# A change to a kernel

A Trainium2 kernel in raw Bass. Each change is traced through the code before it is run; then its result is given, and at the end why.

## The inputs

From the reference program:

~~~python
kernel_name = 'mk_gnn_resnorm_d4_gnn_r32_20a787'
~~~

The reference program's inputs, by name, type and shape:

~~~text
x: float32 [6250, 64]
src: int32 [100000]
dst: int32 [100000]
edge_attr_32: float32 [100000, 32]
edge_type_2: int32 [100000]
L0_gnn_relation_emb: float32 [2, 64]
L0_gnn_att_w: float32 [128, 1]
L0_gnn_att_b: float32 [1]
L0_gnn_W_w: float32 [64, 64]
L0_gnn_W_b: float32 [64]
L1_gnn_W_std: float32 [64, 64]
L1_gnn_a_src_std: float32 [64]
L1_gnn_a_dst_std: float32 [64]
L1_gnn_b_std: float32 [64]
L1_gnn_W_skip: float32 [128, 64]
L1_gnn_a_src_skip: float32 [64]
L1_gnn_a_dst_skip: float32 [64]
L1_gnn_b_skip: float32 [64]
L2_gnn_Wq: float32 [64, 64]
L2_gnn_bq: float32 [64]
L2_gnn_Wk: float32 [64, 64]
L2_gnn_bk: float32 [64]
L2_gnn_Wf: float32 [64, 64]
L2_gnn_bf: float32 [64]
L3_gnn_Wq: float32 [3, 64, 64]
L3_gnn_Wk: float32 [3, 64, 64]
L3_gnn_Wv: float32 [3, 64, 64]
L3_gnn_Wo: float32 [3, 64, 64]
L3_gnn_We: float32 [3, 32, 4]
L3_gnn_Wem: float32 [3, 160, 32]
L3_gnn_bem: float32 [3, 32]
L3_gnn_gn: float32 [3, 64]
L3_gnn_bn: float32 [3, 64]
L3_gnn_ge: float32 [3, 32]
L3_gnn_be: float32 [3, 32]
~~~

## The kernel

This version passes the check below. Parts that the changes do not touch are left out, as marked.

~~~python
from contextlib import ExitStack, contextmanager
import math
import numpy as np
import concourse.bass as bass
from concourse import mybir
F32 = mybir.dt.float32
I32 = mybir.dt.int32
BF16 = mybir.dt.bfloat16
ALU = mybir.AluOpType
ACT = mybir.ActivationFunctionType
AX = mybir.AxisListType
P = 128
N, E, D, DE, NH = 6250, 100000, 64, 32, 4
C = -(-N // P)
NP = P * C
K = 28
CHUNKS = 28
KT = K * CHUNKS
EP = P * KT
LOOPS = CHUNKS // 2
BIG = 1.0e30
REP = 4
ACC_ROWS = 2 * NP + P
E_ROWS = EP + 1 + P
B_ROWS = EP + NP
assert EP >= E and NP > N and KT % K == 0
class Link:
    def __init__(self, eng, sem, base=0):
        self.eng, self.sem, self.base, self.n = eng, sem, base, 0
    def __call__(self, ins):
        self.n += 1
        ins.then_inc(self.sem, 1)
        self.eng.wait_ge(self.sem, self.base + self.n)
def scratch(nc, name, shape, dtype=F32):
    return nc.sbuf_tensor(f"{name}_{nc.next_id()}", shape, dtype)
class Signals(dict):
    def __init__(self, nc, ctx, prefix, names, pairs):
        self.all = []
        for n in names.split():
            self[n] = ctx.enter_context(nc.semaphore(prefix + n))
            self.all.append(self[n])
        for n in pairs.split():
            self[n] = [ctx.enter_context(nc.semaphore(f"{prefix}{n}{i}")) for i in range(2)]
            self.all += self[n]
def words(shapes):
    return sum(math.prod(shape[1:]) for shape in shapes.values())
# ... lines 47 to 59 left out
def runs(numbers):
    out = []
    for n in sorted(numbers):
        if out and n == out[-1][1] + 1:
            out[-1][1] = n
        else:
            out.append([n, n])
    return out
class Phase:
    def __init__(self, nc, ctx):
        self.nc, self.ctx, self.opened, self.sems = nc, ctx, ExitStack(), []
    def signals(self, names, pairs="", prefix=""):
        made = Signals(self.nc, self.ctx, prefix, names, pairs)
        self.sems += made.all
        return made
    def sbuf(self, name, shape, dtype=F32):
        return self.ctx.enter_context(scratch(self.nc, name, shape, dtype))
    def shared(self, name, first, then):
        piece = self.sbuf(name, [P, max(words(first), words(then))])
        return views(piece, first), views(piece, then)
    def psum(self, name, shape):
        return self.ctx.enter_context(self.nc.psum_tensor(f"{name}_{self.nc.next_id()}", shape, F32))
    def block(self, drained=True):
        return self.opened.enter_context(self.nc.Block(no_gpsimd_drain=not drained))
@contextmanager
def phase(nc):
    with ExitStack() as ctx:
        s = Phase(nc, ctx)
        with s.opened:
            yield s
        with nc.Block(no_gpsimd_drain=True) as block:
            @block.gpsimd
            def _(gp):
                gp.dma_reset()
                for first, last in runs(h.num for h in s.sems):
                    gp.sem_clear(range(first, last + 1))
def node_rows(dram):
    return dram.rearrange("(c p) w -> p c w", p=P)
def table_rows(dram):
    return dram.rearrange("(p c) w -> p c w", p=P)
def edge_rows(dram):
    return dram[0:EP, :].rearrange("(p k) w -> p k w", p=P)
def edge_rows_after(dram, n):
    return dram[n:EP + n, :].rearrange("(p k) w -> p k w", p=P)
def offset(ap):
    return bass.IndirectOffsetOnAxis(ap=ap, axis=0)
def bc(ap, n):
    return ap.unsqueeze(len(ap.shape)).to_broadcast([*ap.shape, n])
def mid(ap, n):
    return ap.unsqueeze(1).to_broadcast([ap.shape[0], n, ap.shape[1]])
def flat(ap):
    return ap.rearrange("p a b -> p (a b)")
MASK_ROWS = 16
def mask_rows(bank):
    return bank[:, 0:MASK_ROWS * K].rearrange("p (f k) -> p f k", k=K)
def start_tiles():
    work = {n: [P, KT + 2] for n in ("dst_i", "dst_f", "lo_i", "lo_f", "hi_f", "src_i", "typ_i", "work", "kpos")}
    halves = dict(lo_hot=[P, 2, P, K // 2], hi_hot=[P, 2, C, K // 2], iota_w=[P, P, K // 2])
    later = dict(earlier=[P, K, P], sums=[P, 2, K, D])
    return (work, later), (halves, dict(pairs=[P, 2, K, P]))
def start(nc, g, a):
    with phase(nc) as ph:
        tables, hots = start_tiles()
        work, later = ph.shared("work", *tables)
        halves, pairs = ph.shared("hots", *hots)
        later.update(pairs)
        later["b_rows"] = ph.sbuf("b_rows", [P, 2, K, D])[:]
        banks = ph.psum("banks", [P, 8, 512])[:]
        ph.now = ph.block(drained=False)
        ready = prepare(nc, g, a, ph, banks, work, halves, later["b_rows"])
        layer0_edges(nc, g, a, ph, banks, later, ready)
def prepare(nc, g, a, ph, banks, tiles, halves, b_rows):
# ... lines 132 to 151 left out
    bnd = ph.sbuf("bnd", [P, 8])
    set_i = ph.sbuf("set_i", [P, STEPS, PICKED], I32)
    set_f = ph.sbuf("set_f", [P, STEPS, PICKED])
    picked = ph.sbuf("picked", [P, 2, STEPS, PICKED])
    set_row = ph.sbuf("set_row", [P, STEPS + 1, PICKED])
    turned_keys = ph.sbuf("turned_keys", [(STEPS + 1) * PICKED, P])
    gat_wT = ph.sbuf("gat_wT", [D, D + 2 * D])
    gat_a = ph.sbuf("gat_a", [D, 4])
    ps_hist, ps_cum, ps_tot, ps_w = (banks[:, i] for i in range(2, 6))
    ps_turn = ps_cum[0:(STEPS + 1) * PICKED, 128:256]
    block = ph.now
    LOADS = 7
# ... lines 164 to 202 left out
    def _(gp):
        gp.iota(iota_i[:], [[1, P]], base=0, channel_multiplier=0).then_inc(s["pool_link"], 1)
        gp.iota(pcol_i[:], [[0, 1]], base=0, channel_multiplier=1).then_inc(s["pool_link"], 1)
        gp.iota(ncol_i[:], [[P, C]], base=0, channel_multiplier=1).then_inc(s["pool_link"], 1)
        gp.iota(row_i[:], [[1, C]], base=0, channel_multiplier=C).then_inc(s["pool_link"], 1)
        gp.iota(kpos, [[1, KT]], base=0, channel_multiplier=KT).then_inc(s["pool_link"], 1)
        gp.wait_ge(s["dst_loaded"], 16)
        for k in range(K):
            gp.indirect_dma_start(b_rows[:, 0, k, :], None, g.d_x[:, :],
                                  offset(dst_i[:, 1 + k:2 + k])).then_inc(s["first_rows"], 16)
        gp.wait_ge(s["first_rows"], 16 * K)
    @block.vector
    def _(v):
# ... lines 216 to 219 left out
        nc.vector.memset(zeros[:], 0.0).then_inc(s["zeros_set"], 1)
        v.wait_ge(s["pool_link"], 1)
        link(nc.vector.tensor_copy(g.iota[:], iota_i[:]))
        link(nc.vector.tensor_copy(iota_w[:], bc(g.iota[:], K)))
        v.wait_ge(s["dst_loaded"], 16)
        link(nc.vector.tensor_copy(dst_f[:], dst_i[:]))
        link(nc.vector.tensor_scalar(lo_i[:], dst_i[:, 1:KT + 1], P - 1, None, ALU.bitwise_and))
        link(nc.vector.tensor_copy(lo_f[:], lo_i[:]))
        link(nc.vector.tensor_tensor(hi_f[:], dst_f[:, 1:KT + 1], lo_f[:], ALU.subtract))
        nc.vector.tensor_copy(lo_b[:], lo_f[:])
        link(nc.vector.tensor_scalar(hi_b[:], hi_f[:], 1.0 / P, None, ALU.mult))
        link(nc.vector.memset(g.seed[:], 0.0))
        with v.Fori(0, LOOPS) as t:
            for b in range(2):
                cols = bass.ds((2 * t + b) * K, K)
                v.wait_ge(s["onehot_used"][b], t + 1)
                nc.vector.tensor_tensor(lo_hot[:, b], iota_w[:], mid(lo_b[:, cols], P), ALU.is_equal)
                nc.vector.tensor_tensor(hi_hot[:, b], iota_w[:, 0:C, :], mid(hi_b[:, cols], C),
                                        ALU.is_equal).then_inc(s["onehot_ready"][b], 1)
        link(nc.vector.memset(g.ones[:], 1.0))
        v.wait_ge(s["pool_link"], 5)
        link(nc.vector.tensor_copy(g.pcol[:], pcol_i[:]))
        link(nc.vector.tensor_copy(ncol[:], ncol_i[:]))
        link(nc.vector.tensor_scalar(g.ident[:], g.iota[:], g.pcol[:, 0:1], None, ALU.is_equal))
        link(nc.vector.tensor_scalar(g.before[:], g.iota[:], g.pcol[:, 0:1], None, ALU.is_gt))
        link(nc.vector.tensor_scalar(g.after[:], g.iota[:], g.pcol[:, 0:1], None, ALU.is_lt))
        link(nc.vector.memset(g.same[:, KT:], 0.0))
        link(nc.vector.tensor_tensor(g.same[:, 0:KT], dst_f[:, 1:KT + 1], dst_f[:, 0:KT], ALU.is_equal))
        v.wait_ge(s["hist_done"], 1)
        link(nc.vector.tensor_copy(count[:], ps_hist[:, 0:C]))
        nc.vector.tensor_copy(sums[:, 0], count[:]).then_inc(s["ready"], 1)
        link(nc.vector.tensor_scalar(nonempty[:], count[:], 0.0, None, ALU.is_gt))
        v.wait_ge(s["pe_done"], 1)
        link(nc.vector.tensor_copy(sums[:, 1], ps_tot[:, 0:C]))
        link(nc.vector.tensor_tensor_scan(sums[:, 2], g.ones[:, 0:C], sums[:, 1], 0.0,
                                          ALU.mult, ALU.add))
        link(nc.vector.tensor_tensor(sums[:, 2], sums[:, 2], sums[:, 1], ALU.subtract))
        link(nc.vector.tensor_tensor(sums[:, 3], sums[:, 2], ps_cum[:, 0:C], ALU.add))
        link(nc.vector.tensor_tensor(sums[:, 1], sums[:, 3], count[:], ALU.add))
        link(nc.vector.tensor_scalar(ncol[:], ncol[:], float(EP), None, ALU.add))
        link(nc.vector.tensor_tensor(sums[:, 3], sums[:, 3], ncol[:], ALU.subtract))
        link(nc.vector.tensor_tensor(sums[:, 3], sums[:, 3], nonempty[:], ALU.mult))
        link(nc.vector.tensor_tensor(sums[:, 3], sums[:, 3], ncol[:], ALU.add))
        nc.vector.tensor_copy(g.idx_first[:], sums[:, 3]).then_inc(s["firsts_ready"], 1)
        link(nc.vector.tensor_scalar(sums[:, 1], sums[:, 1], -1.0 - EP, None, ALU.add))
        link(nc.vector.tensor_tensor(sums[:, 1], sums[:, 1], nonempty[:], ALU.mult))
        link(nc.vector.tensor_scalar(sums[:, 1], sums[:, 1], float(EP), None, ALU.add))
        link(nc.vector.tensor_copy(g.idx_last[:], sums[:, 1]))
        def table_row(out, ids, lo, lo_f, hi_f):
            link(nc.vector.tensor_scalar(lo, ids, P - 1, None, ALU.bitwise_and))
            link(nc.vector.tensor_tensor(hi_f, ids, lo, ALU.subtract))
            link(nc.vector.tensor_scalar(lo_f, lo, float(C), None, ALU.mult))
            link(nc.vector.scalar_tensor_tensor(out, hi_f, 1.0 / P, lo_f, ALU.mult, ALU.add))
        v.wait_ge(s["loaded"], 16 * LOADS)
        table_row(g.src[:, 0:KT], src_i[:], lo_i[:], lo_f[:], hi_f[:])
        link(nc.vector.memset(g.src[:, KT:], 0))
        link(nc.vector.memset(set_row[:, STEPS:, :], 0.0))
        for part, ids in enumerate((hi_f, lo_f)):
            nc.vector.tensor_copy(picked[:, part, 0:AHEAD, :], ids[:, K - PICKED * (AHEAD + 1):K - PICKED].rearrange(
                "p (c k) -> p c k", k=PICKED))
            link(nc.vector.tensor_copy(picked[:, part, AHEAD:, :], ids.rearrange("p (c k) -> p c k", k=K)[:, :, K - PICKED:]))
        link(nc.vector.tensor_scalar(set_i[:], picked[:, 0], 37.0 / P, None, ALU.mult))
        link(nc.vector.tensor_scalar(set_i[:], set_i[:], 8, None, ALU.logical_shift_right))
        link(nc.vector.tensor_scalar(set_f[:], set_i[:], float(SET), None, ALU.mult))
        link(nc.vector.scalar_tensor_tensor(g.in_set[:], picked[:, 0], 1.0 / P, set_f[:], ALU.mult, ALU.subtract))
        nc.vector.tensor_tensor(set_row[:, 0:STEPS, :], set_f[:], picked[:, 1], ALU.add).then_inc(s["keys_set"], 1)
        v.wait_ge(s["keys_set"], 1)
        v.wait_ge(s["keys_turned"], 1)
        nc.vector.tensor_copy(turned_keys[:], ps_turn).then_inc(s["keys_set"], 1)
        table_row(g.dst0[:], dst_i[:, 1:2], lo_i[:, 0:1], lo_f[:, 0:1], hi_f[:, 0:1])
        link(nc.vector.scalar_tensor_tensor(g.key[:], typ_i[:], float(NP), g.src[:, 0:KT], ALU.mult, ALU.add))
        link(nc.vector.tensor_copy(g.row[:], row_i[:]))
        link(nc.vector.tensor_scalar(g.cut[:], g.same[:, 0:KT], -1.0, BIG, ALU.add, ALU.mult))
        link(nc.vector.tensor_tensor(work[:], dst_f[:, 2:KT + 2], dst_f[:, 1:KT + 1], ALU.is_equal))
        link(nc.vector.scalar_tensor_tensor(work[:], work[:], 4.0 * EP, kpos[:], ALU.mult, ALU.add))
        link(nc.vector.tensor_reduce(bnd[:, 0:1], work[:], AX.X, ALU.min))
        link(nc.vector.tensor_scalar(bnd[:, 1:2], bnd[:, 0:1], 2.0 * EP, None, ALU.is_lt))
        link(nc.vector.tensor_tensor(bnd[:, 1:2], bnd[:, 1:2], g.same[:, 0:1], ALU.mult))
        link(nc.vector.tensor_scalar(bnd[:, 2:3], g.pcol[:], float(EP + 1), None, ALU.add))
        link(nc.vector.tensor_tensor(bnd[:, 3:4], bnd[:, 0:1], bnd[:, 2:3], ALU.subtract))
        link(nc.vector.tensor_tensor(bnd[:, 3:4], bnd[:, 3:4], bnd[:, 1:2], ALU.mult))
        link(nc.vector.tensor_tensor(bnd[:, 3:4], bnd[:, 3:4], bnd[:, 2:3], ALU.add))
        link(nc.vector.tensor_copy(g.idx_join[:], bnd[:, 3:4]))
        link(nc.vector.tensor_reduce(bnd[:, 4:5], g.same[:, 0:KT], AX.X, ALU.min))
        nc.vector.tensor_scalar(bnd[:, 5:6], bnd[:, 4:5], -1.0, BIG, ALU.add, ALU.mult).then_inc(s["ready"], 1)
        v.wait_ge(s["pe_done"], 2)
        link(nc.vector.tensor_copy(g.pass_cut[:], ps_tot[0:68, 128:256]))
        link(nc.vector.tensor_copy(g.gat_w[:, 0, D:D + 2], ps_w[:, 0:2]))
        link(nc.vector.tensor_copy(g.gat_w[0:D, 1, D:D + 2], ps_w[0:D, 2:4]))
    @block.tensor
    def _(pe):
        for b in range(2):
            pe.sem_inc(s["onehot_used"][b], 1)
        pe.wait_ge(s["dve_link"], 1)
        nc.tensor.matmul(ps_hist[:, 0:C], zero_hot[:], zero_hot[:, 0:C], start=True, stop=False)
        with pe.Fori(0, LOOPS) as t:
            for b in range(2):
                pe.wait_ge(s["onehot_ready"][b], t + 1)
                for k in range(K):
                    mm = nc.tensor.matmul(ps_hist[:, 0:C], lo_hot[:, b, :, k], hi_hot[:, b, :, k],
                                          start=False, stop=False)
                mm.then_inc(s["onehot_used"][b], 1)
        nc.tensor.matmul(ps_hist[:, 0:C], zero_hot[:], zero_hot[:, 0:C],
                         start=False, stop=True).then_inc(s["hist_done"], 1)
        pe.wait_ge(s["ready"], 1)
        nc.tensor.matmul(ps_cum[:, 0:C], g.before[:], sums[:, 0], start=True, stop=True)
        nc.tensor.matmul(ps_tot[:, 0:C], g.ones[:], sums[:, 0], start=True, stop=True).then_inc(s["pe_done"], 1)
        pe.wait_ge(s["keys_set"], 1)
        nc.tensor.transpose(ps_turn, flat(set_row[:]), g.ident[:]).then_inc(s["keys_turned"], 1)
        pe.wait_ge(s["loaded"], 16 * LOADS)
        pe.wait_ge(s["ready"], 2)
        nc.tensor.matmul(ps_tot[0:68, 128:256], bnd[:, 5:6].to_broadcast([P, 68]), g.ident[:],
                         start=True, stop=True)
        nc.tensor.matmul(ps_w[:, 0:2], gat_wT[:, 0:2 * D], gat_a[:, 0:2], start=True, stop=True)
        nc.tensor.matmul(ps_w[0:D, 2:4], gat_wT[:, 2 * D:], gat_a[:, 2:4],
                         start=True, stop=True).then_inc(s["pe_done"], 1)
    return s
def layer0_edges(nc, g, a, ph, banks, tiles, ready):
    BANK = 8
    SG = [(k, min(k + BANK, K)) for k in range(0, K, BANK)]
    KG = [(k, k + 4) for k in range(0, K, 4)]
    SG_BANKS = len(SG)
    SPREAD = [(f, f + MASK_ROWS) for f in range(0, D, MASK_ROWS)]
# ... lines 343 to 362 left out
    PER = K // REP
    LINKS = 6
    @block.sync
    def _(sp):
        sp.dma_start(relw[:], a["rel_rows"].partition_broadcast(P)).then_inc(s["loaded"], 16)
        sp.dma_start(att_b[:], a["att_b"].partition_broadcast(P)).then_inc(s["loaded"], 16)
        sp.wait_ge(s["x_spread"], 16 * C)
        with sp.Fori(0, LOOPS) as t:
            for b in range(2):
                cols = bass.ds((2 * t + b) * K, K)
                sp.wait_ge(s["b_turned"], 2 * t + b + 1)
                sp.dma_start(b_rows[:, 1 - b], edge_rows_after(g.d_b64, K)[:, cols, :]).then_inc(s["b_loaded"][1 - b], 16)
    @block.vector
    def _(v):
# ... lines 377 to 394 left out
        with v.Fori(0, LOOPS) as t:
            for b in range(2):
# ... lines 397 to 412 left out
                for f0, f1 in SPREAD:
                    part = flat(b_f[:, b, f0:f1, :])
                    last = nc.vector.tensor_tensor_scan(part, ps_same[b][:, 0:MASK_ROWS * K], part, 0.0,
                                                        ALU.mult, ALU.add)
                last.then_inc(s["spread_done"][b], 1)
# ... lines 418 to 458 left out
    def _(act):
        act.sem_inc(s["sums_copied"], 1)
        act.sem_inc(s["b_turned"], 1)
        def turn_b(chunk, b, loads):
            nc.scalar.copy(mask_rows(ps_same[b])[:, :, 1:], mid(g.same[:, bass.ds(chunk * K + 1, K - 1)], MASK_ROWS))
            act.wait_ge(s["b_loaded"][b], 16 * loads)
            nc.scalar.copy(b_f[:, b], b_rows[:, b].rearrange("p k f -> p f k")).then_inc(s["b_turned"], 1)
        act.wait_ge(s["shifted"], 2)
        nc.scalar.activation(flat(g.attention[:]), flat(g.attention[:]), ACT.Exp).then_inc(s["exp_done"], 1)
        act.wait_ge(s["zeros_set"], 1)
        act.wait_ge(ready["first_rows"], 16 * K)
        nc.scalar.copy(b_f[:, 0], b_rows[:, 0].rearrange("p k f -> p f k")).then_inc(s["b_turned"], 1)
        with act.Fori(0, LOOPS) as t:
            for b in range(2):
                act.wait_ge(s["pairs_used"][1 - b], t + b + 1)
                act.wait_ge(s["seed_taken"], 2 * t + b + 1)
                turn_b(2 * t + b + 1, 1 - b, t + 1)
                act.wait_ge(s["pairs_used"][b], t + 2)
                for r in range(REP):
                    act.wait_ge(added[b][r], 16 * (PER * t + 1))
                for i, (k0, k1) in enumerate(SG):
                    cp = nc.scalar.copy(flat(sums[:, b, k0:k1, :]), ps_sum[:, i, 0:(k1 - k0) * D])
                cp.then_inc(s["sums_copied"], 1)
    @block.gpsimd
    def _(gp):
        for b in range(2):
            for r in range(REP):
                gp.dma_start(prime[0:1, REP * b + r:REP * b + r + 1], g.d_x[0:1, 0:1]).then_inc(added[b][r], 16)
        gp.wait_ge(ready["b_zeroed"], 16)
        gp.wait_ge(ready["firsts_ready"], 1)
        gp.wait_ge(ready["loaded"], 16 * 7)
        for c in range(C):
            gp.indirect_dma_start(g.d_b64[:, :], offset(g.idx_first[:, c:c + 1]),
                                  g.x[:, c, :], None).then_inc(s["x_spread"], 16)
        gp.wait_ge(ready["acc_zeroed"], 16 * 2 * REP)
        with gp.Fori(0, LOOPS) as t:
            for b in range(2):
                chunk = 2 * t + b
                gp.wait_ge(s["idx_ready"][b], t + 1)
                gp.wait_ge(s["sums_copied"], chunk + 2)
                for k in range(K):
                    r = k % REP
                    if k >= REP:
                        gp.wait_ge(added[b][r], 16 * (PER * t + k // REP + 1))
                    else:
                        gp.wait_ge(added[1 - b][r], 16 * (PER * (t + b) + 1))
                    gp.sem_inc(s["pool_steps"], 1)
                    gp.indirect_dma_start(g.d_acc[r][:, :], offset(idx[:, b, k:k + 1]), sums[:, b, k, :], None,
                                          compute_op=ALU.add).then_inc(added[b][r], 16)
        for r in range(REP):
            for b in range(2):
                gp.wait_ge(added[b][r], 16 * (PER * LOOPS + 1))
        gp.wait_ge(s["x_spread"], 16 * C)
NG = 7
GC = C // NG
GROUPS = [(j * GC, (j + 1) * GC) for j in range(NG)]
COLS = {"gat": 4}
PICKED = max(COLS.values())
AHEAD = 2
STEPS = AHEAD + CHUNKS
SETS = 7
SET = C // SETS
assert SETS * SET == C
def edge_tiles(kind, update=False, clear=None, **_):
    X = COLS.get(kind, 0)
    H = NH if kind == "multi" else 1
    R = D + 2 * H
    TW = {"gat": D + 2, "dot": 2 * D, "multi": 2 * D + DE if update else 2 * D}[kind]
    BW = {"gat": 1, "dot": D, "multi": D + DE if update else D}[kind]
    EW = DE if kind == "multi" else 1
    tiles = dict(b_rows=[P, K, BW], b_f=[P, 2, BW, K], values=[P, 2, R, K], state=[P, 2, K, R],
                 prod=[P, K, D if kind != "gat" else 1], e_rows=[P, 2, K, EW],
                 e_T=[P, K // 4 if kind == "multi" else 1, P], pre=[P, K, EW], sq=[P, K, EW],
                 zeros=[P, K if clear is not None else 1, 96])
    if X:
        tiles.update(hot=[P, 2, X, SETS, P], keys=[P, 2, X, P], found=[P, X, SET, TW])
    return dict(rows=[P, 2, K, TW]), tiles
def widen_maxima(nc, out, maxima, width, heads):
    nc.vector.tensor_copy(out[:, 0:width].rearrange("p (h d) -> p h d", h=heads), bc(maxima, width // heads))
    return nc.vector.tensor_copy(out[:, width:width + heads], maxima)
def edges(nc, g, ph, banks, rows, tiles, ready, kind, a=None, update=False, clear=None):
    H = NH if kind == "multi" else 1
    FZ = D + H
    R = FZ + H
    table = {"gat": g.d_t66, "dot": g.d_t128, "multi": g.d_t160 if update else g.d_t128}[kind]
    TW = table.shape[1]
    v0 = TW - D if kind != "gat" else 0
    k0 = TW - 2 * D
    spread = {"gat": g.d_b1, "dot": g.d_b64, "multi": g.d_b96 if update else g.d_b64}[kind]
    BW = spread.shape[1]
    seed0 = D + 1 if kind == "gat" else 0
    states = g.d_e72 if kind == "multi" else g.d_e66
    multi = kind == "multi"
    EW = DE if multi else 1
    G4 = K // 4
    HALVES = ((0, 4), (4, G4))
    turns = 2 if update else 1
    MR = min(BW, MASK_ROWS)
    PARTS = BW // MR
    PW = MR
    HF = D // H
    if multi:
        FR = HF // 2
        SCANS = [(h * HF + f, h * HF + f + FR, h * FR) for h in range(H) for f in range(0, HF, FR)]
    else:
        FR = FZ // 2 + 1
        SCANS = [(0, FR, 0), (FR, FZ, 0)]
    FA = SCANS[len(SCANS) // 2 - 1][1]
    LINES = [(k, k + K // 4) for k in range(0, K, K // 4)]
    X = COLS.get(kind, 0)
    KG = K - X
    s = ph.signals("pool_steps sp_steps we_read state_init dve_link logits_done exps_done loaded e_turned e_copied "
                   "e_product we_product pre_ready gelu_done centred squared var_ready rooted tail_saved "
                   "b_loaded b_turned spread_done mask_ready factors_wide states_done states_turned zeros_set "
                   "states_half tails_wide tails_turned join_link tails_shifted tails_exp tails_joined tails_given "
                   "hot_made cols_done cols_taken first_copied first_link",
                   "idx_ready e_loaded gathered rows_used stored e_ready e_stored keys_loaded", "edge_")
# ... lines 576 to 606 left out
    def e_columns(b, q):
        return e_rows[:, b, 4 * q:4 * q + 4, :].rearrange("p k f -> p (k f)")
    block = ph.now
    def pairs(eng, body):
        with eng.Fori(0, LOOPS - 1 if X else LOOPS) as t:
            for b in range(2):
                body(t, b, True)
        if X:
            for b in range(2):
                body(LOOPS - 1, b, False)
    def step_keys(n):
        return g.d_key[bass.ds((n - 1) * X * P, X * P)].partition_broadcast(P)
    @block.sync
    def _(sp):
        if multi:
            sp.dma_start(w_e[:], a["w_e"]).then_inc(s["loaded"], 16)
            if update:
                sp.dma_start(w_em[:], a["w_em"]).then_inc(s["loaded"], 16)
                sp.dma_start(gs[:], a["e_norm"].partition_broadcast(P)).then_inc(s["loaded"], 16)
        for n in range(1, AHEAD + 4 if X else 1):
            if n > 2:
                sp.wait_ge(s["hot_made"], X * (n - 2))
# ... lines 629 to 636 left out
        def one(t, b, more):
# ... lines 638 to 646 left out
            if X and more:
                sp.sem_inc(s["sp_steps"], 1)
                sp.wait_ge(s["hot_made"], X * (chunk + AHEAD + 2))
                sp.dma_start(keys[:, b], step_keys(chunk + AHEAD + 4)).then_inc(s["keys_loaded"][b], 16)
            if clear is not None:
                sp.dma_start(edge_rows(clear)[:, cols, :], zeros[:]).then_inc(s["e_stored"][b], 16)
# ... lines 653 to 663 left out
    def _(gp):
        def gather(t, b, columns):
            gp.wait_ge(s["rows_used"][b], t + 1)
            gp.wait_ge(s["idx_ready"][b], t + 1)
            gp.sem_inc(s["pool_steps"], 1)
            for k in range(columns):
                gp.indirect_dma_start(rows[:, b, k, :], None, table[:, :],
                                      offset(idx[:, b, k:k + 1])).then_inc(s["gathered"][b], 16)
        if X:
            gather(0, 0, KG - X * AHEAD)
            gather(0, 1, KG)
        with gp.Fori(1 if X else 0, LOOPS) as t:
# ... lines 676 to 678 left out
        gp.wait_ge(ready["seeded"], 16)
        gp.wait_ge(s["gathered"][0], 16 * (KG * LOOPS - X * AHEAD))
        gp.wait_ge(s["gathered"][1], 16 * KG * LOOPS)
    @block.scalar
    def _(act):
        def turn_e(n):
            for half, (q0, q1) in enumerate(HALVES):
                act.wait_ge(s["e_turned"], 2 * n + half + 1)
                nc.scalar.copy(flat(e_T[:, q0:q1, :]), ps_eT[:, 0:(q1 - q0) * P]).then_inc(s["e_copied"], 1)
        def widen_mask(start):
            nc.scalar.copy(same_w[:, :, 1:], mid(g.same[:, bass.ds(start + 1, K - 1)], MR)).then_inc(s["mask_ready"], 1)
        def turn_b(chunk, b):
            act.wait_ge(s["b_loaded"], 16 * (chunk + 1))
            nc.scalar.copy(b_f[:, b], b_rows[:].rearrange("p k f -> p f k")).then_inc(s["b_turned"], 1)
# ... lines 693 to 752 left out
    def _(pe):
        def columns(n, place, first=False):
            for i in range(X):
                if not first:
                    pe.wait_ge(s["cols_taken"], X * (n - 2) + i + 1)
                pe.wait_ge(s["hot_made"], X * (n - 1) + i + 1)
                for j in range(SETS):
                    mm = nc.tensor.matmul(ps_cols[i], hot[:, place, i, j, :],
                                          flat(g.proj[:, j * SET:(j + 1) * SET, :]),
                                          start=j == 0, stop=j == SETS - 1)
                mm.then_inc(s["cols_done"], 1)
        if X:
            pe.wait_ge(ready["result_copied"], ready["copied"])
            columns(1, 1, True)
            for n in range(2, AHEAD + 3):
                columns(n, n % 2)
            with pe.Fori(0, LOOPS - 1) as t:
                for b in range(2):
                    columns(2 * t + b + AHEAD + 3, 1 - b)
        def join_tails():
            pe.wait_ge(s["tails_wide"], 1)
            nc.tensor.transpose(ps_t[0:FZ, 0:P], g.tail[:, 0:FZ], g.ident[:])
            nc.tensor.transpose(ps_t[0:FZ, P:2 * P], wide[:], g.ident[:]).then_inc(s["tails_turned"], 1)
            pe.wait_ge(s["tails_joined"], 1)
            nc.tensor.transpose(ps_b[:, 0:FZ], sm[:, 0:P], g.ident[0:FZ, 0:FZ])
            nc.tensor.transpose(ps_b[:, FZ:2 * FZ], mx[:, 0:P], g.ident[0:FZ, 0:FZ]).then_inc(s["tails_given"], 1)
# ... lines 779 to 782 left out
        def turn(n, b):
            for half, (q0, q1) in enumerate(HALVES):
                if half:
                    pe.wait_ge(s["e_copied"], 2 * n + 1)
                for q in range(q0, q1):
                    mm = nc.tensor.transpose(ps_eT[:, (q - q0) * P:(q - q0 + 1) * P],
                                             e_columns(b, q), g.ident[:])
                mm.then_inc(s["e_turned"], 1)
        def old_product(chunk, b, round_, again=True):
            pe.wait_ge(s["e_loaded"][b], 16 * (round_ + 1))
            turn(2 * chunk, b)
            if again:
                pe.wait_ge(s["pre_ready"], chunk)
            for q in range(G4):
                if q % 4 == 0:
                    pe.wait_ge(s["e_copied"], 4 * chunk + q // 4 + 1)
                mm = nc.tensor.matmul(ps_em[:, q // 4, (q % 4) * P:(q % 4 + 1) * P], e_T[:, q, :],
                                      w_em[:], start=True, stop=True)
            mm.then_inc(s["e_product"], 1)
# ... lines 802 to 823 left out
    LINKS = {"gat": 6, "dot": 7, "multi": 13 if update else 6}[kind] + (2 if X else 0)
    @block.vector
    def _(v):
        def one_hots(place, loads):
            v.wait_ge(s["keys_loaded"][place], 16 * loads)
            for i in range(X):
                nc.vector.tensor_tensor(hot[:, place, i], mid(keys[:, place, i, :], SETS), bc(ps_first, P),
                                        ALU.is_equal).then_inc(s["hot_made"], 1)
        def pick(n, out, link):
            link(nc.vector.tensor_tensor(member[:], mid(g.iota[:, 0:SET], X), bc(g.in_set[:, n - 1, :], SET), ALU.is_equal))
            for i in range(X):
                v.wait_ge(s["cols_done"], X * (n - 1) + i + 1)
                nc.vector.tensor_tensor(found[:, i], ps_cols[i].rearrange("p (c w) -> p c w", w=TW),
                                        bc(member[:, i], TW), ALU.mult).then_inc(s["cols_taken"], 1)
            v.wait_ge(s["cols_taken"], X * n)
            link(nc.vector.tensor_reduce(out, found.rearrange("p x c w -> p x w c"), AX.X, ALU.add))
# ... lines 840 to 843 left out
        if X:
            nc.vector.tensor_copy(ps_first, first_rows).then_inc(s["first_copied"], 1)
            v.wait_ge(s["first_copied"], 1)
            v.wait_ge(ready["result_copied"], ready["copied"])
            one_hots(1, 1)
            one_hots(0, 1)
            link = Link(v, s["first_link"])
            for n in range(AHEAD):
                pick(n + 1, rows[:, 0, KG - X * (AHEAD - n):K - X * (AHEAD - n), :], link)
                one_hots((n + 3) % 2, (n + 4) // 2)
        v.wait_ge(ready["spread_done"], 16 * C)
        v.wait_ge(ready["seeded"], 16)
# ... lines 856 to 869 left out
        def spread_part(chunk, b, start, i, before):
            if i == 0:
                v.wait_ge(s["b_turned"], chunk + 1)
                first = b_f[:, b, :, 0]
                nc.vector.scalar_tensor_tensor(first, before, g.same[:, bass.ds(start, 1)], first,
                                               ALU.mult, ALU.add).then_inc(s["spread_done"], 1)
                v.wait_ge(s["spread_done"], (PARTS + 1) * chunk + 1)
                v.wait_ge(s["mask_ready"], chunk + 1)
            part = flat(b_f[:, b, i * PW:(i + 1) * PW, :])
            mask = ps_same[:, 0:PW * K]
            nc.vector.tensor_tensor_scan(part, mask, part, 0.0, ALU.mult, ALU.add).then_inc(s["spread_done"], 1)
        for i in range(PARTS):
            spread_part(0, 0, 0, i, g.seed[:, seed0:seed0 + BW])
        if X:
            pick(AHEAD + 1, rows[:, 0, KG:K, :], link)
            one_hots((AHEAD + 3) % 2, (AHEAD + 4) // 2)
        def one(t, b, more):
            chunk = 2 * t + b
            link = Link(v, s["dve_link"], chunk * LINKS)
            G, B, V = rows[:, b], b_f[:, b].rearrange("p f k -> p k f"), values[:, b]
            cut_c = g.cut[:, bass.ds(chunk * K, K)]
            def spread_next(i):
                spread_part(chunk + 1, 1 - b, (chunk + 1) * K, i, b_f[:, b, :, K - 1])
            v.wait_ge(s["spread_done"], (PARTS + 1) * (chunk + 1))
            v.wait_ge(s["gathered"][b], 16 * (KG * (t + 1) - (X * AHEAD if b == 0 else 0)))
            nc.vector.tensor_copy(idx[:, b], g.src[:, bass.ds((chunk + 2) * K, K)]).then_inc(s["idx_ready"][b], 1)
            if update:
# ... lines 897 to 924 left out
            else:
                for i, (q0, q1) in enumerate(LINES):
                    last = nc.vector.tensor_tensor(prod[:, q0:q1], G[:, q0:q1, k0:k0 + D], B[:, q0:q1, 0:D], ALU.mult)
                    if update and i < 3:
                        spread_next(PARTS - 3 + i)
                link(last)
                link(nc.vector.tensor_reduce(logits[:].rearrange("p h k -> p k h"),
                                             prod[:].rearrange("p k (h d) -> p k h d", h=H), AX.X, ALU.add))
                if kind == "dot":
                    link(nc.vector.scalar_tensor_tensor(logits[:, 0], logits[:, 0], 0.2, logits[:, 0],
                                                        ALU.mult, ALU.max))
            if multi:
                v.wait_ge(s["we_product"], chunk + 1)
                nc.vector.scalar_tensor_tensor(
                    logits[:], logits[:], 0.25, ps_we[:, 0:K * NH].rearrange("p (k h) -> p h k", h=NH),
                    ALU.mult, ALU.add).then_inc(s["we_read"], 1)
                v.wait_ge(s["we_read"], chunk + 2)
            for h in range(H):
                last = nc.vector.tensor_tensor_scan(maxima[:, h, 1:], cut_c, logits[:, h], maxima[:, h, 0:1],
                                                    ALU.add, ALU.max)
            link(last)
            nc.vector.tensor_tensor(factors[:, 1], logits[:], maxima[:, :, 1:], ALU.subtract)
            link(nc.vector.tensor_tensor(factors[:, 0], maxima[:, :, 0:K], mid(cut_c, H), ALU.add))
            nc.vector.tensor_tensor(factors[:, 0], factors[:, 0], maxima[:, :, 1:], ALU.subtract).then_inc(s["logits_done"], 1)
            if kind != "gat" and not update:
                for i in range(PARTS):
                    spread_next(i)
            v.wait_ge(s["logits_done"], chunk + 1)
            v.wait_ge(s["states_turned"], chunk + 1)
            nc.vector.tensor_copy(V[:, FZ:R, :], maxima[:, :, 1:])
            nc.vector.tensor_copy(maxima[:, :, 0:1], maxima[:, :, K:K + 1])
            v.wait_ge(s["exps_done"], chunk + 1)
            nc.vector.tensor_copy(V[:, D:FZ, :], weights)
            nc.vector.tensor_tensor(V[:, 0:D, :].rearrange("p (h d) k -> p h d k", h=H),
                                    G[:, :, v0:v0 + D].rearrange("p k (h d) -> p h d k", h=H),
                                    weights.unsqueeze(2).to_broadcast([P, H, HF, K]),
                                    ALU.mult).then_inc(s["rows_used"][b], 1)
            before = values[:, 1 - b, 0:FZ, K - 1]
            nc.vector.tensor_tensor(given[:, 0:D].rearrange("p (h d) -> p h d", h=H),
                                    before[:, 0:D].rearrange("p (h d) -> p h d", h=H),
                                    bc(first_f[:], HF), ALU.mult)
            link(nc.vector.tensor_tensor(given[:, D:FZ], before[:, D:FZ], first_f[:], ALU.mult))
            v.wait_ge(s["rows_used"][b], t + 2)
            link(nc.vector.tensor_tensor(V[:, 0:FZ, 0], V[:, 0:FZ, 0], given[:], ALU.add))
            v.wait_ge(s["factors_wide"], chunk + 1)
            if multi:
                nc.vector.tensor_tensor_scan(flat(V[:, D:FZ, :]), flat(keep_z), flat(V[:, D:FZ, :]), 0.0,
                                             ALU.mult, ALU.add)
            for f0, f1, m in SCANS:
                last = nc.vector.tensor_tensor_scan(flat(V[:, f0:f1, :]), flat(keep[:, m:m + f1 - f0, :]),
                                                    flat(V[:, f0:f1, :]), 0.0, ALU.mult, ALU.add)
                if f1 == FA:
                    last.then_inc(s["states_half"], 1)
            last.then_inc(s["states_done"], 1)
            v.wait_ge(s["states_done"], chunk + 1)
            if X and (more or b == 0):
                pick(chunk + AHEAD + 2, rows[:, 1 - b, KG:K, :], link)
            if X and more:
                one_hots(b, t + 3 + b)
            assert link.n == LINKS or not more, (kind, update, link.n)
        pairs(v, one)
        nc.vector.memset(mx[:, 0:1], -BIG)
        nc.vector.memset(sm[:, 0:1], 0.0)
        nc.vector.tensor_copy(g.tail[:, 0:R], values[:, 1, :, K - 1])
        widen_maxima(nc, wide, values[:, 1, FZ:R, K - 1], D, H).then_inc(s["tails_wide"], 1)
        link = Link(v, s["join_link"])
        v.wait_ge(s["tails_wide"], 1)
        v.wait_ge(s["tails_turned"], 1)
        link(nc.vector.tensor_tensor_scan(mx[:, 1:], g.pass_cut[0:FZ, :], ps_t[0:FZ, P:2 * P], mx[:, 0:1],
                                          ALU.add, ALU.max))
        nc.vector.tensor_tensor(fac[:, 1], ps_t[0:FZ, P:2 * P], mx[:, 1:], ALU.subtract)
        link(nc.vector.tensor_tensor(fac[:, 0], mx[:, 0:P], g.pass_cut[0:FZ, :], ALU.add))
        nc.vector.tensor_tensor(fac[:, 0], fac[:, 0], mx[:, 1:], ALU.subtract).then_inc(s["tails_shifted"], 1)
        v.wait_ge(s["tails_exp"], 1)
        link(nc.vector.tensor_tensor(fac[:, 1], fac[:, 1], ps_t[0:FZ, 0:P], ALU.mult))
        nc.vector.tensor_tensor_scan(sm[:, 1:], fac[:, 0], fac[:, 1], sm[:, 0:1], ALU.mult, ALU.add).then_inc(s["tails_joined"], 1)
        v.wait_ge(s["tails_given"], 1)
        link(nc.vector.tensor_copy(g.given[:, 0:2 * FZ], ps_b))
PART_BUFS = 4
TURNS = ((0, 4), (4, GC))
assert C == NG * GC and GC <= 8
def node_tiles(kind, width=D, extra=False, w_o=None, out_w=0, out=None, **_):
    R = D + 2 * (NH if kind == "multi" else 1)
    summing = kind == "sum"
    tiles = dict(agg=[P, C, D], part=[P, PART_BUFS if summing else 1, 2, REP, GC * D if summing else 1],
                 st=[P, C, 1 if summing else R], own=[P, GC, D], tmp=[P, GC, D])
    if out is None and out_w:
        tiles["out"] = [P, C, out_w]
    turned = dict(agg_T=[D + 1 if summing else D, 2 if w_o is not None else 1, GC, P],
                  rows_T=[width + (1 if extra else 0), 2, GC, P])
    return turned, tiles
def nodes(nc, g, ph, banks, turned, tiles, kind, rows=None, bias=None, gelu=False, renew=False, w_o=None, h_norm=None, copy=None,
          store=None,
          width=D, weights=None, from_sbuf=False, extra=False, out_w=0, out=None, tables=(),
          spread=None, seed=None):
    H = NH if kind == "multi" else 1
    FZ = D + H
    R = FZ + H
    states = g.d_e72 if kind == "multi" else g.d_e66
    gat, multi, summing = kind == "gat", kind == "multi", kind == "sum"
    norm = renew or not gat
    norms = 2 if store is not None else 1
    mix = multi or summing
    mix_in = D + 1 if summing else D
    PARTS, BUFS = 2 * REP, PART_BUFS
    if mix:
        order = [("mix", 0)]
        for j in range(NG):
            order += ([("mix", j + 1)] if j + 1 < NG else []) + [("project", j)]
    else:
        order = [("project", j) for j in range(NG)]
    if not out_w:
        order = [o for o in order if o[0] == "mix"]
    place = {o: i for i, o in enumerate(order)}
    per = 512 // out_w if out_w else GC
    pieces = [(k, min(k + per, GC)) for k in range(0, GC, per)]
    NB = len(pieces)
# ... lines 1042 to 1048 left out
    agg_T, rows_T = turned["agg_T"], turned["rows_T"]
    agg, part, st, own, tmp = (tiles[n] for n in "agg part st own tmp".split())
    wide = ph.sbuf("wide", [P, FZ])
    edge_state = ph.sbuf("edge_state", [P, R])
# ... lines 1053 to 1069 left out
    def _(sp):
# ... lines 1071 to 1076 left out
        def load_sums(j):
            for ty in range(2):
                for r in range(REP):
                    sums = table_rows(g.d_acc[r][ty * NP:(ty + 1) * NP, :])[:, slice(*groups[j]), :]
                    sp.dma_start(part[:, j % BUFS, ty, r, :].rearrange("p (c f) -> p c f", f=D),
                                 sums).then_inc(s[f"collected{j}"], 16)
        if summing:
# ... lines 1084 to 1101 left out
    def _(v):
        link = Link(v, s["dve_link"])
        def join():
            v.wait_ge(s["boundary"], 16)
            link(widen_maxima(nc, wide, edge_state[:, FZ:R], D, H))
            given = g.given[:, 0:2 * FZ].rearrange("p (a f) -> p a f", a=2)
            link(nc.vector.tensor_tensor(both[:], wide[:], given[:, 1], ALU.max))
            nc.vector.tensor_tensor(fac2[:, 0], wide[:], both[:], ALU.subtract)
            nc.vector.tensor_tensor(fac2[:, 1], given[:, 1], both[:], ALU.subtract).then_inc(s["scanned"], 1)
            v.wait_ge(s["tails_exp"], 1)
            nc.vector.tensor_tensor(fac2[:, 0], fac2[:, 0], edge_state[:, 0:FZ], ALU.mult)
            link(nc.vector.tensor_tensor(fac2[:, 1], fac2[:, 1], given[:, 0], ALU.mult))
            nc.vector.tensor_tensor(merged[:, 0:FZ], fac2[:, 0], fac2[:, 1], ALU.add)
            nc.vector.tensor_copy(merged[:, FZ:R], both[:, D:FZ]).then_inc(s["scanned"], 1)
# ... lines 1116 to 1123 left out
        def finish(j):
            cols = slice(*groups[j])
            v.wait_ge(s[f"collected{j}"], 16 * (PARTS if summing else GC))
            if summing:
                sums = part[:, j % BUFS]
                link(nc.vector.tensor_tensor(sums[:, :, 0:2], sums[:, :, 0:2], sums[:, :, 2:4], ALU.add))
                link(nc.vector.tensor_tensor(sums[:, :, 0], sums[:, :, 0], sums[:, :, 1], ALU.add))
# ... lines 1131 to 1204 left out
    def turned_rows(step, j):
        return (agg, agg_T, D) if step == "mix" else (rows, rows_T, width)
# ... lines 1207 to 1211 left out
        def functions(j):
            cols = slice(*groups[j])
            if gat:
                act.wait_ge(s["shifted"], j + 1)
                nc.scalar.activation(flat(share[:]), flat(share[:]), ACT.Exp).then_inc(s["exp_done"], 1)
            if gelu:
                act.wait_ge(s["summed"], j + 1)
                nc.scalar.activation(fresh[:, cols, :], fresh[:, cols, :], ACT.Gelu).then_inc(s["gelu_done"], 1)
            for n in range(norms if norm else 0):
                act.wait_ge(s["var_ready"], norms * j + n + 1)
                nc.scalar.activation(stat[:, 1], stat[:, 1], ACT.Sqrt).then_inc(s["rooted"], 1)
        def copy_turned(step, j):
            _, turned_T, w = turned_rows(step, j)
            if j >= 2:
                act.wait_ge(s["mixed" if step == "mix" else "multiplied"], j - 1 if step == "mix" else NB * (j - 1))
            for i, (k0, k1) in enumerate(TURNS):
                act.wait_ge(s["turned"], 2 * place[step, j] + i + 1)
                nc.scalar.copy(flat(turned_T[0:w, j % 2, k0:k1, :]),
                               ps_turn[i][0:w, 0:(k1 - k0) * P]).then_inc(s["turn_copied"], 1)
        def before_projection(j):
            if summing:
                act.wait_ge(s["mixed"], j + 1)
                nc.scalar.activation(agg[:, slice(*groups[j]), :].rearrange("p c f -> p (c f)"),
                                     ps_mix[:, 0:GC * D], ACT.Tanh).then_inc(s["activated"], 1)
            if mix and j + 1 < NG:
                copy_turned("mix", j + 1)
            functions(j)
# ... lines 1239 to 1312 left out
def layer(nc, g, node, edge=None):
    with phase(nc) as ph:
        turned, rows = ph.shared("turned", *[f for f, _ in (node_tiles(**node), edge_tiles(**edge) if edge else ({}, {}))])
        wide, chunk = ph.shared("wide", *[f for _, f in (node_tiles(**node), edge_tiles(**edge) if edge else ({}, {}))])
        banks = ph.psum("banks", [P, 8, 512])[:]
        ph.now = ph.block()
        ready = nodes(nc, g, ph, banks, turned, wide, **node)
        if edge:
            edges(nc, g, ph, banks, rows, chunk, ready, **edge)
class Graph:
    pass
def build(nc, a, out):
    g = Graph()
    with ExitStack() as ctx:
        def sb(name, shape, dt=F32):
            return ctx.enter_context(nc.sbuf_tensor(name, shape, dt))
        def dram(name, shape, dt=F32):
            return nc.dram_tensor(name, shape, dt, kind="Internal").ap()
        g.x, g.h = sb("x", [P, C, D]), sb("h", [P, C, D])
        g.ident, g.ones, g.iota = sb("ident", [P, P]), sb("ones", [P, P]), sb("iota", [P, P])
        g.before, g.after = sb("before", [P, P]), sb("after", [P, P])
# ... lines 1334 to 1337 left out
        g.key = sb("key", [P, KT])
        g.in_set = sb("in_set", [P, STEPS, PICKED])
        g.attention = sb("attention", [P, 2, C])
        g.pass_cut = sb("pass_cut", [68, P])
# ... lines 1342 to 1352 left out
        g.d_edge = dram("d_edge", [EP, DE])
        g.d_key = dram("d_key", [(STEPS + 1) * PICKED * P])
        start(nc, g, a)
        def w_edges(i):
            return {k: a[k][i] for k in ("w_e", "w_em", "e_norm")}
# ... lines 1358 to 1380 left out
_OUT = ((N, D), "float32")
def lay_out(x, src, dst, edge_attr_32, edge_type_2, L0_gnn_relation_emb, L0_gnn_att_w, L0_gnn_att_b, L0_gnn_W_w,
# ... lines 1383 to 1386 left out
    def padded(v, shape, fill=0):
        out = np.full(shape, fill, v.dtype)
        out[tuple(slice(0, n) for n in v.shape)] = v
        return out
    ids = np.full(EP + 2, NP - 1, np.int32)
    ids[0] = -1
    ids[1:E + 1] = dst
    f = np.float32
    L = L3_gnn_Wq.shape[0]
# ... lines 1396 to 1414 left out
    return {
        "x_pad": padded(x, (NP, D)),
        "dst_ext": np.stack([ids[p * KT:p * KT + KT + 2] for p in range(P)]),
        "src_pad": padded(src, (EP,), NP - 1).reshape(P, KT),
        "type_pad": padded(edge_type_2, (EP,)).reshape(P, KT),
# ... lines 1420 to 1430 left out
def kernel(**inputs):
    import concourse.bacc as bacc
    from concourse.bass_utils import run_bass_kernel_spmd
    laid = {k: np.ascontiguousarray(v) for k, v in lay_out(**{k: np.asarray(v) for k, v in inputs.items()}).items()}
    nc = bacc.Bacc("TRN2", target_bir_lowering=False, num_devices=1,
                   dynamic_dma_scratch_size=32768)
    aps = {k: nc.dram_tensor(f"in_{k}", v.shape, mybir.dt.from_np(v.dtype), kind="ExternalInput").ap()
           for k, v in laid.items()}
    out = nc.dram_tensor("out_0", (NP, D), F32, kind="ExternalOutput").ap()
    build(nc, aps, out)
    r = run_bass_kernel_spmd(nc, [{f"in_{k}": v for k, v in laid.items()}], core_ids=[0])
    return np.ascontiguousarray(r.results[0]["out_0"][0:N])
~~~

## The check

Each version is built for the chip and then run in the instruction-level simulator with its race detector on. The run must end, and the outputs must be finite and agree with the reference within bounds. A version can fail by a data race, a semaphore race, a deadlock, NaN or inf, wrong values, a read of memory that it has not written, or a refusal by the build. The simulator fills memory that was never written with NaN and refuses most reads of bytes that still belong to an earlier tile.

## Change 1, to the kernel above

~~~diff
--- before.py
+++ after.py
@@ -275,7 +275,8 @@
         link(nc.vector.memset(g.src[:, KT:], 0))
         link(nc.vector.memset(set_row[:, STEPS:, :], 0.0))
         for part, ids in enumerate((hi_f, lo_f)):
-            nc.vector.tensor_copy(picked[:, part, 0:AHEAD, :], ids[:, K - PICKED * (AHEAD + 1):K - PICKED].rearrange(
+            if AHEAD:
+              nc.vector.tensor_copy(picked[:, part, 0:AHEAD, :], ids[:, K - PICKED * (AHEAD + 1):K - PICKED].rearrange(
                 "p (c k) -> p c k", k=PICKED))
             link(nc.vector.tensor_copy(picked[:, part, AHEAD:, :], ids.rearrange("p (c k) -> p c k", k=K)[:, :, K - PICKED:]))
         link(nc.vector.tensor_scalar(set_i[:], picked[:, 0], 37.0 / P, None, ALU.mult))
@@ -514,7 +515,7 @@
 GROUPS = [(j * GC, (j + 1) * GC) for j in range(NG)]
 COLS = {"gat": 4}
 PICKED = max(COLS.values())
-AHEAD = 2
+AHEAD = 0
 STEPS = AHEAD + CHUNKS
 SETS = 7
 SET = C // SETS
@@ -980,7 +981,7 @@
             if X and (more or b == 0):
                 pick(chunk + AHEAD + 2, rows[:, 1 - b, KG:K, :], link)
             if X and more:
-                one_hots(b, t + 3 + b)
+                one_hots(b, t + 2 + AHEAD // 2 + b)
             assert link.n == LINKS or not more, (kind, update, link.n)
         pairs(v, one)
         nc.vector.memset(mx[:, 0:1], -BIG)
~~~

### Trace

1. Hunks in diff order.
 - `prepare`: the first copy into `picked[:, part, 0:AHEAD, :]` gets an `if AHEAD:` guard.
 - `AHEAD = 2` becomes 0. `STEPS` goes from 30 to 28, which resizes `picked`, `set_i`, `set_f`, `set_row`, `turned_keys`, `ps_turn`, `g.in_set` and `g.d_key`. It also moves step numbers, key loads, gather widths, and the counts on `hot_made`, `cols_taken`, `cols_done` and `gathered`.
 - `one`: the load count `t + 3 + b` becomes `t + 2 + AHEAD // 2 + b`.

2. Are all slots of `picked` written without the first copy? `picked[:, part, AHEAD:, :]` is now slots 0..27. Its source `[:, :, K - PICKED:]` is [P, 28, 4], an equal shape. The skipped copy was not wrapped in `link`, so no `dve_link` value moves.

3. Does slot n-1 still name the right edges? Formerly slots 0 and 1 held columns 16..23 of chunk 0, and slot 2 held its columns 24..27. Now slot 0 holds columns 24..27 of chunk 0, and slot c those of chunk c. `pick(AHEAD + 1, rows[:, 0, KG:K, :], link)` is `pick(1)`, for chunk 0. `pick(chunk + AHEAD + 2, rows[:, 1 - b, KG:K, :], link)` is step chunk+2, for chunk+1. These match.

4. Who now fills columns 16..23 of chunk 0? `gather(0, 0, KG - X * AHEAD)` gathers 24 columns, 0..23. DVE waits `16 * (KG * (t + 1) - (X * AHEAD if b == 0 else 0))`, which is 384 at t=0. The final wait is 16*24*14 for each buffer. The gather lines inside the loop are left out; these totals need 24 columns per trip, as before.

5. Turned keys: `flat(set_row[:])` is [128, 116], the transpose output is `ps_cum[0:116, 128:256]`, and `turned_keys` is [116, 128]. All start at partition 0, with 512 bytes per partition inside one bank. `set_row[:, STEPS:, :]` is slot 28, set by the memset. `d_key` has 29*4*128 = 14848 elements. The store into it is among lines left out.

6. Key loads: the prologue is `range(1, 4)`, so steps 1, 2, 3, with step 3 waiting `hot_made` 4. The DMA lines there are left out. In `one`, step chunk+4 goes into `keys[:, b]` after `hot_made >= X * (chunk + 2)`, so the reader of step chunk+2, which used that place, is done. Chunk 0 waits 8; chunk 13 loads step 17 after 60; chunk 25 loads step 29. That reads elements 28*512 to 29*512, exactly the end of the tensor. No overrun follows.

7. Does the new load count name the right load? Step n needs load (n+1)//2 in place n%2. `one_hots(1, 1)` and `one_hots(0, 1)` are steps 1 and 2. After `pick(1)`, `one_hots((AHEAD + 3) % 2, (AHEAD + 4) // 2)` is place 1, load 2: step 3. In `one`, step chunk+4 is place b. Chunk 0 asks t+2+b = 2 (step 4, load 2); chunk 1 asks 3 (step 5, load 3); chunk 13 (t=6, b=1) asks 9 (step 17, load 9); chunk 25 (t=12, b=1) asks 15 (step 29, load 15). The old `t + 3 + b` would have asked one too many; the edited line agrees with the loads.

8. PE side: `columns(1, 1, True)`, then `range(2, 3)` gives `columns(2, 0)`, and the loop runs `columns(2 * t + b + 3, 1 - b)`, steps 3..28. Step 2 waits `cols_taken` 1..4; step 28 waits up to 108. DVE takes step n in `pick(n)`, and the last is chunk 26 with `pick(28)`, reading `g.in_set[:, 27]`, the last slot. No missing or surplus step.

9. Could the shorter lead cause a circular wait? DVE makes hot 1 and 2; PE multiplies step 1; DVE picks 1 and makes hot 3 once key 3 lands, which needs only `hot_made` 4. PE step 2 needs pick 1 and hot 2. Chunk 0: DVE picks 2, then makes hot 4, whose load needs `hot_made` 8, already reached. Each wait points backward, so no cycle appears in the printed lines.

10. Is `hot` overwritten under PE? Step 3 reuses place 1 after `pick(1)` waited `cols_done` 4, and step 4 reuses place 0 after `cols_done` 8. The increment sits on the last matmul of each column, and the Trainium skill says matmuls complete in program order. `ps_cols[i]` is rewritten only after its `cols_taken`.

11. `link` is still created from `first_link` before the empty loop, so `pick(1)` has it; its waits are 1 and 2. In `one`, `pick` still adds two links, so the assertion on `LINKS` holds. Sizes shrink or stay, so space cannot newly run out.

12. Forecast: no fault found. The riskiest access is `one_hots` reading `keys[:, b]` for step chunk+4; `t + 2 + AHEAD // 2 + b` together with the `X * (chunk + AHEAD + 2)` wait closes it. Residual risk lies in the left-out key DMAs. A pass is expected.

Verdict before the run: it passes the check (chance of passing: 92 in 100).

### Result

The version passed the check. It also gave the right result on a Trainium2 chip.

## Why change 1 passed

A near version deadlocked:

~~~text
DeadlockException: Deadlock detected!
simulate(): machine quiescent with 12 timeline(s) still parked — deadlock:
  Core 0: ACT waits for DVE, DVE waits for SP, SP waits for ACT.
  The program has branches, so an instruction said to be still to come may never run.
  Core 0: ACT is stuck at I-2836 (Activation, kernel.py:728): edge_logits_done (Sem186) is 1 and must be >= 2. DVE I-3209 (TensorTensor, kernel.py:949) adds 1 on each pass of its loop, and DVE is stuck in that loop at I-3271; 5 more instructions would add to it.
[cut]
~~~

From that version to this one:

~~~diff
--- before.py
+++ after.py
@@ -982,5 +982,5 @@
                 pick(chunk + AHEAD + 2, rows[:, 1 - b, KG:K, :], link)
             if X and more:
-                one_hots(b, t + 3 + b)
+                one_hots(b, t + 2 + AHEAD // 2 + b)
             assert link.n == LINKS or not more, (kind, update, link.n)
         pairs(v, one)
~~~

With `AHEAD = 0` the easiest thing to break is the pairing of key loads with one-hots. SP loads step chunk + 4 into `keys[:, b]`, and `one_hots(b, ...)` must wait for exactly that load. Chunk 0 needs step 4, the second load of place 0 after step 2. The new `t + 2 + AHEAD // 2 + b` gives 2, a wait for 32.

The near version kept `t + 3 + b`, which gives 3 and a wait for 48. The third load of place 0 is step 6, which SP issues only in chunk 2, behind `sp.wait_ge(s["hot_made"], X * (chunk + AHEAD + 2))`, that is 16. DVE has made steps 1 to 3 by then, a count of 12, and the missing four are the one-hots it is blocked on.

The message fits. `edge_logits_done` is 1, so DVE finished chunk 0's logits and stopped before chunk 1's, and ACT waits for 2. The message does not print what I-3271 waits for; likely it is this `keys_loaded` wait. It also has SP waiting for ACT, in a line not printed, so SP stopped before its own `hot_made` wait could close the cycle.

The rule comes from the code: a wait may count only loads issued before anything that depends on what the waiter does after that wait. At `AHEAD = 2` the two expressions are equal, so the old constant was right there.

The trace in hindsight. The forecast was right. Step 7 decided it: the recounted loads 2, 3, 9 and 15 for chunks 0, 1, 13 and 25 match the new expression, and "The old `t + 3 + b` would have asked one too many" is the near version's fault. Step 9 followed the start-up order but did not draw the deadlock from the old count.



Step 4 rested on the left-out gather lines, step 5 on the left-out store to `d_key`, and step 6 on the left-out prologue DMAs. The simulator pass settles these doubts in the checked run. The chip run, separately, gave the right result.

To carry over. When the lead of a pipelined load is changed, recount every hard-coded load count in its waits against the loads issued by then; one too many can ask for a load that itself waits on the waiter.
